# Ordering VectorE instructions against each other around its reused scratch: attention product halves, head sums, layer-norm statistics and RoPE temporaries

A Trainium2 kernel in raw Bass, reviewed for correctness before it was run.

## The reference

~~~python
import numpy as np
import jax
import jax.numpy as jnp
def _softmax(x, axis=-1):
    return jax.nn.softmax(x, axis=axis)
def _gelu(x):
    return jax.nn.gelu(x, approximate=True)
def _silu(x):
    return jax.nn.silu(x)
def _sigmoid(x):
    return jax.nn.sigmoid(x)
def _layernorm(x, axis=-1, eps=1e-05):
    m = jnp.mean(x, axis=axis, keepdims=True)
    v = jnp.var(x, axis=axis, keepdims=True)
    return (x - m) / jnp.sqrt(v + eps)
def _scatter_add(tgt, idx, src, axis=0):
    return tgt.at[idx].add(src)
def _segment_sum(src, seg, n):
    return jax.ops.segment_sum(src, seg, n)
kernel_name = 'mk_macaron_d1_jaxref_r4_000b4e'
def setup_inputs(seed: int=0):
    np.random.seed(seed)
    _w = jnp.asarray
    def _L0_attn_setup():
        import jax, jax.numpy as jnp
        import numpy as np
        B, S, HIDDEN, H = (4, 1024, 512, 16)
        HD = HIDDEN // H
        def apply_rope(x, inv_freq):
            seq_len = x.shape[1]
            t = jnp.arange(seq_len, dtype=jnp.float32)[:, None]
            angle = t * inv_freq[None, :]
            sin = jnp.sin(angle)[None, :, None, :]
            cos = jnp.cos(angle)[None, :, None, :]
            x1, x2 = (x[..., ::2], x[..., 1::2])
            return jnp.concatenate([x1 * cos - x2 * sin, x1 * sin + x2 * cos], axis=-1)
        key = jax.random.key(seed)
        ks = jax.random.split(key, 5)
        x = jax.random.normal(ks[0], (B, S, HIDDEN), dtype=jnp.float32)
        scale = 1.0 / np.sqrt(HIDDEN)
        wq = jax.random.normal(ks[1], (HIDDEN, HIDDEN), dtype=jnp.float32) * scale
        wk = jax.random.normal(ks[2], (HIDDEN, HIDDEN), dtype=jnp.float32) * scale
        wv = jax.random.normal(ks[3], (HIDDEN, HIDDEN), dtype=jnp.float32) * scale
        wo = jax.random.normal(ks[4], (HIDDEN, HIDDEN), dtype=jnp.float32) * scale
        inv_freq = (1.0 / 10000.0 ** (np.arange(0, HD, 2, dtype=np.float32) / HD)).astype(np.float32)
        inv_freq = jnp.asarray(inv_freq)
        return {'x': x, 'wq': wq, 'wk': wk, 'wv': wv, 'wo': wo, 'inv_freq': inv_freq}
    _L0_attn_in = _L0_attn_setup()
    def _L0_ffn_setup():
        import jax, jax.numpy as jnp
        import numpy as np
        B, S, D, H = (4, 512, 512, 2048)
        def fwht(x):
            orig_shape = x.shape
            n = orig_shape[-1]
            x = x.reshape(-1, n)
            h = 1
            while h < n:
                xb = x.reshape(-1, n // (2 * h), 2, h)
                a = xb[:, :, 0, :]
                b = xb[:, :, 1, :]
                x = jnp.stack([a + b, a - b], axis=2).reshape(-1, n)
                h *= 2
            scale = jnp.asarray(1.0 / np.sqrt(n), dtype=x.dtype)
            return (x * scale).reshape(orig_shape)
        key = jax.random.key(seed)
        kx, k1, k2, k3 = jax.random.split(key, 4)
        x = jax.random.normal(kx, (B, S, D), dtype=jnp.float32)
        W1 = jax.random.normal(k1, (H, D), dtype=jnp.float32) * (1.0 / np.sqrt(D))
        W2 = jax.random.normal(k2, (D, H), dtype=jnp.float32) * (1.0 / np.sqrt(H))
        W3 = jax.random.normal(k3, (H, D), dtype=jnp.float32) * (1.0 / np.sqrt(D))
        return {'x': x, 'W1': W1, 'W2': W2, 'W3': W3}
    _L0_ffn_in = _L0_ffn_setup()
    _d = {'L0_attn_x': _L0_attn_in['x'], 'L0_attn_wq': _L0_attn_in['wq'], 'L0_attn_wk': _L0_attn_in['wk'], 'L0_attn_wv': _L0_attn_in['wv'], 'L0_attn_wo': _L0_attn_in['wo'], 'L0_attn_inv_freq': _L0_attn_in['inv_freq'], 'L0_ffn_W1': _L0_ffn_in['W1'], 'L0_ffn_W2': _L0_ffn_in['W2'], 'L0_ffn_W3': _L0_ffn_in['W3']}
    _x0 = _d['L0_attn_x']
    _d['L0_attn_x'] = jax.random.normal(jax.random.fold_in(jax.random.key(seed), 1), (4, 1024, 512), dtype=_x0.dtype)
    del _x0
    return _d
def reference(L0_attn_x, L0_attn_wq, L0_attn_wk, L0_attn_wv, L0_attn_wo, L0_attn_inv_freq, L0_ffn_W1, L0_ffn_W2, L0_ffn_W3):
    def _L0_attn_ref(x, wq, wk, wv, wo, inv_freq):
        import jax, jax.numpy as jnp
        import numpy as np
        B, S, HIDDEN, H = (4, 1024, 512, 16)
        HD = HIDDEN // H
        def apply_rope(x, inv_freq):
            seq_len = x.shape[1]
            t = jnp.arange(seq_len, dtype=jnp.float32)[:, None]
            angle = t * inv_freq[None, :]
            sin = jnp.sin(angle)[None, :, None, :]
            cos = jnp.cos(angle)[None, :, None, :]
            x1, x2 = (x[..., ::2], x[..., 1::2])
            return jnp.concatenate([x1 * cos - x2 * sin, x1 * sin + x2 * cos], axis=-1)
        b, s, _ = x.shape
        q = (x @ wq.T).reshape(b, s, H, HD)
        k = (x @ wk.T).reshape(b, s, H, HD)
        v = (x @ wv.T).reshape(b, s, H, HD)
        q = apply_rope(q, inv_freq)
        k = apply_rope(k, inv_freq)
        scores = jnp.einsum('bshd,bstd->bsht', q, k) / jnp.sqrt(jnp.float32(HD))
        weights = jax.nn.softmax(scores, axis=-1)
        attn = jnp.einsum('bsht,bstd->bshd', weights, v)
        attn = attn.reshape(b, s, HIDDEN)
        return attn @ wo.T
    def _L0_ffn_ref(x, W1, W2, W3):
        import jax, jax.numpy as jnp
        import numpy as np
        B, S, D, H = (4, 512, 512, 2048)
        def fwht(x):
            orig_shape = x.shape
            n = orig_shape[-1]
            x = x.reshape(-1, n)
            h = 1
            while h < n:
                xb = x.reshape(-1, n // (2 * h), 2, h)
                a = xb[:, :, 0, :]
                b = xb[:, :, 1, :]
                x = jnp.stack([a + b, a - b], axis=2).reshape(-1, n)
                h *= 2
            scale = jnp.asarray(1.0 / np.sqrt(n), dtype=x.dtype)
            return (x * scale).reshape(orig_shape)
        up_gate = jnp.einsum('bsd,hd->bsh', x, W1)
        up_lin = jnp.einsum('bsd,hd->bsh', x, W3)
        hidden = jax.nn.silu(up_gate) * up_lin
        hidden = fwht(hidden)
        out = jnp.einsum('bsh,dh->bsd', hidden, W2)
        return out
    x = L0_attn_x
    x = x + 0.5 * _L0_ffn_ref(_layernorm(x, axis=-1), L0_ffn_W1, L0_ffn_W2, L0_ffn_W3)
    x = x + _L0_attn_ref(_layernorm(x, axis=-1), L0_attn_wq, L0_attn_wk, L0_attn_wv, L0_attn_wo, L0_attn_inv_freq)
    x = x + 0.5 * _L0_ffn_ref(_layernorm(x, axis=-1), L0_ffn_W1, L0_ffn_W2, L0_ffn_W3)
    return x
_drawn_inputs = setup_inputs
def setup_inputs(seed=0):
    import zlib
    import numpy as np
    out = dict(_drawn_inputs(seed))
    spreads = {}
    factors = {}
    for name, (base, spread) in spreads.items():
        noise = np.random.default_rng([zlib.crc32(name.encode()), seed]).standard_normal(out[name].shape)
        drawn = base * np.exp(spread * noise) if base else spread * noise
        out[name] = jnp.asarray(drawn.astype(out[name].dtype))
    for name, factor in factors.items():
        out[name] = (out[name] * factor).astype(out[name].dtype)
    return out
~~~

## The kernel before

This version failed with a data race:

~~~text
RaceCondition: Single-core race (core 0)
WRITE(prod) without proper synchronization with prior op READ(prod) which is DVE instruction #177, but this WRITE is only synchronized with DVE instructions through #176.
Prior Instruction I-3502 : DVE TensorReduce wait:S[s_dve]>=58 out=[dt.float32@scores_set:[[256, 128], [1, 32]]] in=[dt.float32@prod_set:[[2048, 128], [32, 32], [1, 32]]] op=AluOpType.add axis=AxisListType.X  update:S[s_dve]++1
Current Instruction I-3505 : DVE TensorTensor out=[dt.float32@prod_set:[[2048, 128], [1, 1024]]] in=[dt.float32@tok_set+128:[[8192, 128], [32, 2], [0, 16], [1, 32]], dt.float32@tok_set+512:[[8192, 128], [0, 2], [1, 512]]] op=AluOpType.mult  update:S[s_dve]++1
~~~

~~~python
from contextlib import ExitStack
import numpy as np
import concourse.bass as bass
from concourse import mybir
FP32 = mybir.dt.float32
FP32R = mybir.dt.float32r
ALU = mybir.AluOpType
ACT = mybir.ActivationFunctionType
AX = mybir.AxisListType
B, S, D, HID = 4, 1024, 512, 2048
HEADS = 16
HD = D // HEADS
NF = HD // 2
P = 128
TOK = 512
TILES = B * S // TOK
SUBS = TOK // P
KT = D // P
HT = HID // P
POS = S // P
EPS = 1e-5
DOWN_SCALE = 0.5 / float(np.sqrt(HID))
SCORE_SCALE = 1.0 / float(np.sqrt(HD))
Q, K, V, O = range(4)
ADDS_TILE = 4
class Count:
    def __init__(self, sem):
        self.sem, self.start, self.k = sem, 0, 0
    def mark(self, ins):
        ins.then_inc(self.sem, 1)
        self.k += 1
        return self.start + self.k
def wide(ap, dim, n):
    shape = list(ap.shape)
    shape[dim] = n
    return ap.broadcast_to(shape)
def build(nc, x, up_raw, w2t, attn_raw, inv_freq, hadamard, identity, out):
    ctx = ExitStack()
    with ctx:
        def sb(name, shape, dt=FP32):
            return ctx.enter_context(nc.sbuf_tensor(name, shape, dt))
        def sem(name):
            return ctx.enter_context(nc.semaphore(name))
        up_pairs = nc.dram_tensor("up_pairs", [HT, P, 2 * 2 * KT * P], FP32).ap()
        down_pairs = nc.dram_tensor("down_pairs", [HT, P, 2 * D], FP32).ap()
        w_attn = sb("w_attn", [P, 4, 2, KT, D], FP32R)
        w_up = sb("w_up", [P, 2, 2, 2, KT, P], FP32R)
        w_down = sb("w_down", [P, 2, 2, D], FP32R)
        xt = [sb(f"xt{i}", [P, 2, KT, TOK], FP32R) for i in range(2)]
        hid = sb("hid", [P, 2, 2, TOK], FP32R)
        gated = sb("gated", [P, 2, TOK])
        x_in = sb("x_in", [P, SUBS, D])
        x_mid = sb("x_mid", [P, SUBS, D])
        x_out = sb("x_out", [P, SUBS, D])
        tok = sb("tok", [P, 4 * SUBS, D])
        prod = sb("prod", [P, 2, 2 * HEADS * HD])
        scores = sb("scores", [P, HEADS, HEADS])
        head_max = sb("head_max", [P, HEADS])
        head_sum = sb("head_sum", [P, HEADS])
        cos_t = sb("cos_t", [P, TILES * SUBS, NF])
        sin_t = sb("sin_t", [P, TILES * SUBS, NF])
        ident = sb("ident", [P, P])
        hada = sb("hada", [P, P])
        freq = sb("freq", [P, NF])
        stats = sb("stats", [P, SUBS, 6])
        mean_var = sb("mean_var", [P, SUBS, 2])
        rstd = sb("rstd", [P, SUBS])
        eps = sb("eps", [P, SUBS])
        mixed = sb("mixed", [P, HEADS, HD])
        carrier = sb("carrier", [P, 2])
        minus_half = sb("minus_half", [P, SUBS])
        acc = ctx.enter_context(nc.psum_tensor("acc", [P, SUBS, TOK], FP32))
        gu = ctx.enter_context(nc.psum_tensor("gu", [P, 4, TOK], FP32))
        s_const = sem("s_const")
        s_w2 = sem("s_w2")
        s_x = sem("s_x")
        s_attn_raw = [sem(f"s_attn_raw{m}") for m in range(4)]
        s_up_raw = [sem(f"s_up_raw{i}") for i in range(2)]
        s_up_loaded = [sem(f"s_up_loaded{i}") for i in range(2)]
        s_down_loaded = [sem(f"s_down_loaded{i}") for i in range(2)]
        s_up_stored = [sem(f"s_up_stored{i}") for i in range(2)]
        s_down_stored = [sem(f"s_down_stored{i}") for i in range(2)]
        s_out_stored = sem("s_out_stored")
        s_tabs = sem("s_tabs")
        s_trig = sem("s_trig")
        s_angle = sem("s_angle")
        s_fwht = sem("s_fwht")
        s_had_ps = sem("s_had_ps")
        s_down_hi = sem("s_down_hi")
        s_down_lo = sem("s_down_lo")
        s_up_hi = sem("s_up_hi")
        s_up_lo = sem("s_up_lo")
        s_wattn = sem("s_wattn")
        s_up_done = sem("s_up_done")
        s_silu = sem("s_silu")
        s_h = sem("s_h")
        s_hid_hi = sem("s_hid_hi")
        s_hid_lo = sem("s_hid_lo")
        s_down_done = sem("s_down_done")
        s_added = sem("s_added")
        s_var = sem("s_var")
        s_eps = sem("s_eps")
        s_rstd = sem("s_rstd")
        s_ln = sem("s_ln")
        s_xt_ps = sem("s_xt_ps")
        s_xt_hi = sem("s_xt_hi")
        s_xt_lo = sem("s_xt_lo")
        s_wo = sem("s_wo")
        s_x2 = sem("s_x2")
        s_mid = sem("s_mid")
        s_qk = sem("s_qk")
        s_rope = sem("s_rope")
        s_v_ps = sem("s_v_ps")
        s_v = sem("s_v")
        s_shift = sem("s_shift")
        s_exp = sem("s_exp")
        s_attn = sem("s_attn")
        s_dve = sem("s_dve")
        s_pool = sem("s_pool")
        block = ctx.enter_context(nc.Block())
        LAST = TILES - 1
        x_v = x.rearrange("(i s p) d -> i p s d", p=P, s=SUBS)
        out_v = out.rearrange("(i s p) d -> i p s d", p=P, s=SUBS)
        @block.sync
        def _(sp):
            def up_slot(u):
                return w_up[:, u].rearrange("p a b c d -> p (a b c d)").bitcast(FP32)
            def down_slot(u):
                return w_down[:, u].rearrange("p a n -> p (a n)").bitcast(FP32)
            def slab(pairs, j):
                return pairs[bass.ds(j, 1)].rearrange("o p n -> p (o n)")
            sp.dma_start(tok[:], w2t.rearrange("a p n -> p a n")).then_inc(s_w2, 16)
            sp.dma_start(hada[:], hadamard).then_inc(s_const, 16)
            sp.dma_start(ident[:], identity).then_inc(s_const, 16)
            sp.dma_start(freq[:], wide(inv_freq.rearrange("(a f) -> a f", a=1), 0, P)).then_inc(s_const, 16)
            sp.dma_start(x_in[:], x_v[0]).then_inc(s_x, 16)
            for j in range(2):
                sp.dma_start(prod[:, j, :], up_raw[j]).then_inc(s_up_raw[j], 16)
            for a in range(HT):
                sp.wait_ge(s_down_hi, a + 1)
                sp.wait_ge(s_down_lo, a + 1)
                sp.dma_start(down_pairs[a], down_slot(a % 2)).then_inc(s_down_stored[a % 2], 16)
            for u in range(2):
                sp.wait_ge(s_down_stored[u], 8 * HT)
            for m in range(4):
                sp.dma_start(tok[:, 4 * m:4 * m + 4, :], attn_raw[m]).then_inc(s_attn_raw[m], 16)
            for j in range(2):
                sp.dma_start(down_slot(j), down_pairs[j]).then_inc(s_down_loaded[j], 16)
            with sp.Fori(0, HT // 2 - 1) as jj:
                for u in range(2):
                    sp.wait_ge(s_up_hi, 2 * jj + u + 1)
                    sp.wait_ge(s_up_lo, 2 * jj + u + 1)
                    sp.dma_start(slab(up_pairs, 2 * jj + u), up_slot(u)).then_inc(s_up_stored[u], 16)
                    sp.dma_start(prod[:, u, :],
                                 slab(up_raw, 2 * jj + u + 2)).then_inc(s_up_raw[u], 16)
                    sp.wait_ge(s_down_done, 2 * jj + u + 1)
                    sp.dma_start(down_slot(u), slab(down_pairs, 2 * jj + u + 2)).then_inc(s_down_loaded[u], 16)
            for u in range(2):
                j = HT - 2 + u
                sp.wait_ge(s_up_hi, j + 1)
                sp.wait_ge(s_up_lo, j + 1)
                sp.dma_start(up_pairs[j], up_slot(u)).then_inc(s_up_stored[u], 16)
            for u in range(2):
                sp.wait_ge(s_up_stored[u], 8 * HT)
            def load_up(j, u):
                sp.dma_start(up_slot(u), slab(up_pairs, j)).then_inc(s_up_loaded[u], 16)
            def load_down(j, u):
                sp.dma_start(down_slot(u), slab(down_pairs, j)).then_inc(s_down_loaded[u], 16)
            def weights(b):
                with sp.Fori(0, HT // 2) as jj:
                    for u in range(2):
                        sp.wait_ge(s_up_done, HT * b + 2 * jj + u - 1)
                        load_up(2 * jj + u, u)
                        sp.wait_ge(s_down_done, HT * b + 2 * jj + u - 1)
                        load_down(2 * jj + u, u)
            sp.wait_ge(s_mid, 1)
            sp.dma_start(x_in[:], x_v[1]).then_inc(s_x, 16)
            def iteration(i, last):
                weights(2 * i - 1)
                if not last:
                    sp.wait_ge(s_mid, i + 1)
                    sp.dma_start(x_in[:].rearrange("p s d -> p s d"),
                                 x_v[bass.ds(i + 1, 1)].rearrange("o p s d -> p (o s) d")).then_inc(s_x, 16)
                weights(2 * i)
                sp.wait_ge(s_added, SUBS * (2 * i + 1))
                sp.dma_start(out_v[bass.ds(i - 1, 1)].rearrange("o p s d -> p (o s) d"), x_out[:]).then_inc(s_out_stored, 16)
            with sp.Fori(1, LAST) as i:
                iteration(i, False)
            iteration(LAST, True)
            weights(2 * TILES - 1)
            sp.wait_ge(s_added, SUBS * 2 * TILES)
            sp.dma_start(out_v[LAST], x_out[:]).then_inc(s_out_stored, 16)
            sp.wait_ge(s_out_stored, 16 * TILES)
        @block.tensor
        def _(pe):
            def products(o, w_hi, w_lo, m_hi, m_lo, first, last):
                nc.tensor.matmul(o, w_hi, m_hi, start=first, stop=False)
                nc.tensor.matmul(o, w_hi, m_lo, start=False, stop=False)
                return nc.tensor.matmul(o, w_lo, m_hi, start=False, stop=last)
            def up(n, u, X):
                for w in range(2):
                    for k in range(KT):
                        ins = products(gu[:, 2 * u + w, :], w_up[:, u, 0, w, k, :], w_up[:, u, 1, w, k, :],
                                       X[:, 0, k, :], X[:, 1, k, :], k == 0, k == KT - 1)
                ins.then_inc(s_up_done, 1)
            def down(n, u, first, last):
                pe.wait_ge(s_hid_lo, n + 1)
                for s in range(SUBS):
                    ins = products(acc[:, s, :], hid[:, u, 0, s * P:(s + 1) * P], hid[:, u, 1, s * P:(s + 1) * P],
                                   w_down[:, u, 0, :], w_down[:, u, 1, :], first, last)
                ins.then_inc(s_down_done, 1)
            def transposes(src, bank, ks):
                for k in ks:
                    for s in range(SUBS):
                        ins = nc.tensor.transpose(bank[:, k, s * P:(s + 1) * P], tok[:, src(s), k * P:(k + 1) * P], ident[:])
                    ins.then_inc(s_xt_ps, 1)
            def ffn(b, X, build, before_build=None, src=None, first_block=False):
                n0 = HT * b
                def slabs(j, jj, u, kind):
                    if kind == "up":
                        if first_block:
                            pe.wait_ge(s_up_hi, j + 1)
                            pe.wait_ge(s_up_lo, j + 1)
                        else:
                            pe.wait_ge(s_up_loaded[u], 16 * (HT // 2 * (b - 1) + jj + 1))
                    else:
                        pe.wait_ge(s_down_loaded[u], 16 * (HT // 2 * b + jj + 1))
                slabs(0, 0, 0, "up")
                up(n0, 0, X)
                slabs(1, 0, 1, "up")
                up(n0 + 1, 1, X)
                if not first_block:
                    pe.wait_ge(s_added, SUBS * b)
                else:
                    pe.wait_ge(s_down_lo, HT)
                    pe.wait_ge(s_down_hi, HT)
                slabs(0, 0, 0, "down")
                down(n0, 0, True, False)
                with pe.Fori(1, HT // 2) as jj:
                    for u in range(2):
                        slabs(2 * jj + u, jj, u, "up")
                        pe.wait_ge(s_h, n0 + 2 * jj + u - 1)
                        up(n0 + 2 * jj + u, u, X)
                        v = 1 - u
                        slabs(2 * jj + u - 1, jj - v, v, "down")
                        down(n0 + 2 * jj + u - 1, v, False, False)
                if build:
                    before_build()
                    pe.wait_ge(s_h, n0 + HT - 1)
                    transposes(src, gu, (0, 1))
                    pe.wait_ge(s_h, n0 + HT)
                    transposes(src, gu, (2, 3))
                slabs(HT - 1, HT // 2 - 1, 1, "down")
                down(n0 + HT - 1, 1, False, True)
            def project(m, o, X, s):
                for k in range(KT):
                    ins = products(o, X[:, 0, k, s * P:(s + 1) * P], X[:, 1, k, s * P:(s + 1) * P],
                                   w_attn[:, m, 0, k, :], w_attn[:, m, 1, k, :], k == 0, k == KT - 1)
                return ins
            def qkv(i, X, ln, build, first):
                pe.wait_ge(s_xt_lo, 4 * (build + 1))
                for s in range(SUBS):
                    if s < 2:
                        if not first:
                            pe.wait_ge(s_x2, SUBS * (i - 1) + 2 * s + 2)
                    else:
                        pe.wait_ge(s_rope, SUBS * i + s - 1)
                    for m in (Q, K):
                        ins = project(m, gu[:, 2 * (s % 2) + m, :], X, s)
                    ins.then_inc(s_qk, 1)
                    if s == 1 and not first:
                        pe.wait_ge(s_ln, ln + 1)
                        transposes(lambda t: 12 + t, acc, range(KT))
                for s in range(SUBS):
                    pe.wait_ge(s_rope, SUBS * i + s // 2 + 3)
                    project(V, gu[:, s, :], X, s).then_inc(s_v_ps, 1)
            pe.wait_ge(s_const, 48)
            pe.wait_ge(s_fwht, 1)
            for a in range(HT):
                if a >= 4:
                    pe.wait_ge(s_down_hi, a - 3)
                    pe.wait_ge(s_down_lo, a - 3)
                nc.tensor.matmul(acc[:, a % 4, :], hada[:], tok[:, a, :], start=True, stop=True).then_inc(s_had_ps, 1)
            pe.wait_ge(s_ln, 1)
            for k in range(KT):
                for s in range(SUBS):
                    ins = nc.tensor.transpose(gu[:, k, s * P:(s + 1) * P], x_mid[:, s, k * P:(k + 1) * P], ident[:])
                ins.then_inc(s_xt_ps, 1)
            pe.wait_ge(s_xt_lo, 4)
            ffn(0, xt[0], False, first_block=True)
            pe.wait_ge(s_ln, 2)
            transposes(lambda s: 12 + s, acc, range(KT))
            pe.wait_ge(s_wattn, 4)
            qkv(0, xt[0], None, 1, True)
            pe.wait_ge(s_ln, 3)
            pe.wait_ge(s_v, SUBS)
            transposes(lambda s: 12 + s, gu, range(KT))
            def wo(i, build):
                pe.wait_ge(s_xt_lo, 4 * (build + 1))
                for s in range(SUBS):
                    project(O, gu[:, s, :], xt[1], s).then_inc(s_wo, 1)
            def iteration(i, last):
                e, l = 3 + 4 * (i - 1), 3 + 3 * (i - 1)
                pe.wait_ge(s_xt_lo, 4 * e)
                ffn(2 * i - 1, xt[0], True, lambda: pe.wait_ge(s_attn, SUBS * i), lambda s: 2 * s)
                wo(i, e)
                pe.wait_ge(s_ln, l + 1)
                transposes(lambda s: 12 + s, acc, range(KT))
                qkv(i, xt[0], l + 1, e + 1, False)
                pe.wait_ge(s_xt_lo, 4 * (e + 3))
                pe.wait_ge(s_v, SUBS * (i + 1))
                ffn(2 * i, xt[1], not last, lambda: pe.wait_ge(s_ln, l + 3), lambda s: 12 + s)
            with pe.Fori(1, LAST) as i:
                iteration(i, False)
            iteration(LAST, True)
            e, l = 3 + 4 * LAST - 1, 3 + 3 * LAST - 1
            pe.wait_ge(s_attn, SUBS * TILES)
            pe.wait_ge(s_h, HT * (2 * TILES - 1))
            transposes(lambda s: 2 * s, gu, range(KT))
            wo(TILES, e)
            pe.wait_ge(s_ln, l + 1)
            pe.wait_ge(s_added, SUBS * (2 * TILES - 1))
            transposes(lambda s: 12 + s, acc, range(KT))
            pe.wait_ge(s_xt_lo, 4 * (e + 2))
            pe.wait_ge(s_x2, SUBS * TILES)
            ffn(2 * TILES - 1, xt[1], False)
        @block.scalar
        def _(act):
            def silu(n, u, wait):
                act.wait_ge(s_up_done, n + 1)
                if wait:
                    act.wait_ge(s_hid_lo, n - 1)
                nc.scalar.activation(gated[:, u, :], gu[:, 2 * u, :], ACT.Silu).then_inc(s_silu, 1)
            def hid_high(n, u, wait):
                act.wait_ge(s_h, n + 1)
                if wait:
                    act.wait_ge(s_down_done, n - 1)
                nc.scalar.activation(hid[:, u, 0, :], gated[:, u, :], ACT.Copy).then_inc(s_hid_hi, 1)
            def xt_high(X, bank, build):
                for k in range(KT):
                    act.wait_ge(s_xt_ps, 4 * build + k + 1)
                    nc.scalar.activation(X[:, 0, k, :], bank[:, k, :], ACT.Copy).then_inc(s_xt_hi, 1)
            def ffn(b, attention):
                n0 = HT * b
                if attention is None:
                    with act.Fori(0, HT // 2) as jj:
                        for u in range(2):
                            silu(n0 + 2 * jj + u, u, True)
                            hid_high(n0 + 2 * jj + u, u, True)
                else:
                    with act.Fori(0, 2) as h:
                        for j in range(HT // 2):
                            silu(n0 + 8 * h + j, j % 2, True)
                            hid_high(n0 + 8 * h + j, j % 2, True)
                            if j == HT // 4:
                                exp(attention + h)
            def exp(c):
                act.wait_ge(s_shift, c + 1)
                nc.scalar.activation(scores[:], scores[:], ACT.Exp, scale=SCORE_SCALE).then_inc(s_exp, 1)
            act.wait_ge(s_angle, 1)
            nc.scalar.activation(sin_t[:, 0:POS], sin_t[:, 0:POS], ACT.Sin).then_inc(s_trig, 1)
            nc.scalar.activation(cos_t[:, 0:POS], cos_t[:, 0:POS], ACT.Sin).then_inc(s_trig, 1)
            act.wait_ge(s_trig, 2)
            for r in range(1, B):
                nc.scalar.activation(sin_t[:, r * POS:(r + 1) * POS], sin_t[:, 0:POS], ACT.Copy).then_inc(s_trig, 1)
                nc.scalar.activation(cos_t[:, r * POS:(r + 1) * POS], cos_t[:, 0:POS], ACT.Copy).then_inc(s_trig, 1)
            for a in range(HT):
                act.wait_ge(s_had_ps, a + 1)
                if a >= 2:
                    act.wait_ge(s_down_stored[a % 2], 16 * (a // 2))
                nc.scalar.activation(w_down[:, a % 2, 0, :], acc[:, a % 4, :], ACT.Copy, scale=DOWN_SCALE).then_inc(s_down_hi, 1)
            xt_high(xt[0], gu, 0)
            def up_high(n, jj, u, wait):
                act.wait_ge(s_up_raw[u], 16 * (jj + 1))
                if wait:
                    act.wait_ge(s_up_done, n - 1)
                    act.wait_ge(s_up_stored[u], 16 * jj)
                nc.scalar.activation(w_up[:, u, 0].rearrange("p a b c -> p (a b c)"), prod[:, u, :], ACT.Copy).then_inc(s_up_hi, 1)
            up_high(0, 0, 0, False)
            up_high(1, 0, 1, False)
            for u in range(2):
                silu(u, u, False)
                hid_high(u, u, False)
            with act.Fori(1, HT // 2) as jj:
                for u in range(2):
                    up_high(2 * jj + u, jj, u, True)
                    silu(2 * jj + u, u, True)
                    hid_high(2 * jj + u, u, True)
            def move_x(i):
                act.wait_ge(s_added, SUBS * (2 * i) if not isinstance(i, int) or i > 0 else SUBS)
                act.wait_ge(s_ln, 3 + 3 * (i - 1) + 1 if not isinstance(i, int) or i > 0 else 2)
                if not isinstance(i, int) or i > 0:
                    act.wait_ge(s_x2, SUBS * i)
                nc.scalar.activation(x_mid[:], x_in[:], ACT.Copy).then_inc(s_mid, 1)
            def values(i):
                for s in range(SUBS):
                    act.wait_ge(s_v_ps, SUBS * i + s + 1)
                    nc.scalar.activation(tok[:, 8 + s, :], gu[:, s, :], ACT.Copy).then_inc(s_v, 1)
            xt_high(xt[0], acc, 1)
            move_x(0)
            values(0)
            xt_high(xt[0], gu, 2)
            for c in range(2):
                exp(c)
            def iteration(i, last):
                e = 3 + 4 * (i - 1)
                ffn(2 * i - 1, SUBS * (i - 1) + 2)
                xt_high(xt[1], gu, e)
                xt_high(xt[0], acc, e + 1)
                move_x(i)
                xt_high(xt[1], acc, e + 2)
                values(i)
                ffn(2 * i, SUBS * i)
                if not last:
                    xt_high(xt[0], gu, e + 3)
            with act.Fori(1, LAST) as i:
                iteration(i, False)
            iteration(LAST, True)
            for c in (SUBS * TILES - 2, SUBS * TILES - 1):
                exp(c)
            e = 3 + 4 * LAST - 1
            xt_high(xt[1], gu, e)
            xt_high(xt[1], acc, e + 1)
            ffn(2 * TILES - 1, None)
        @block.gpsimd
        def _(pool):
            nc.gpsimd.memset(minus_half[:], -0.5).then_inc(s_tabs, 1)
            nc.gpsimd.memset(eps[:], EPS).then_inc(s_tabs, 1)
            nc.gpsimd.iota(scores[:].rearrange("p a b -> p (a b)")[:, 0:POS], pattern=[[P, POS]], base=0,
                           channel_multiplier=1, allow_small_or_imprecise_dtypes=True).then_inc(s_tabs, 1)
            pool.wait_ge(s_tabs, 3)
            def inverse_root(l):
                pool.wait_ge(s_var, l + 1)
                nc.gpsimd.tensor_tensor(rstd[:], mean_var[:, :, 1], eps[:], ALU.add).then_inc(s_eps, 1)
                pool.wait_ge(s_eps, l + 1)
                nc.gpsimd.tensor_tensor(rstd[:], rstd[:], minus_half[:], ALU.pow).then_inc(s_rstd, 1)
            inverse_root(0)
            for m in range(4):
                pool.wait_ge(s_attn_raw[m], 16)
                raw = tok[:, 4 * m:4 * m + 4, :]
                nc.gpsimd.tensor_copy(w_attn[:, m, 0], raw).then_inc(s_pool, 1)
                pool.wait_ge(s_pool, m + 1)
                nc.gpsimd.tensor_tensor(w_attn[:, m, 1], raw, w_attn[:, m, 0].bitcast(FP32), ALU.subtract).then_inc(s_wattn, 1)
            with pool.Fori(1, 3 + 3 * LAST) as l:
                inverse_root(l)
        @block.vector
        def _(dve):
            chain = Count(s_dve)
            def link(ins):
                dve.wait_ge(s_dve, chain.mark(ins))
            def carry(sem, value):
                dve.wait_ge(sem, value)
                nc.vector.tensor_copy(carrier[:, 1:2], carrier[:, 0:1])
            def h_and_low(n, u, wait, between, wait_dve=True):
                dve.wait_ge(s_silu, n + 1)
                nc.vector.tensor_tensor(gated[:, u, :], gated[:, u, :], gu[:, 2 * u + 1, :], ALU.mult).then_inc(s_h, 1)
                between()
                dve.wait_ge(s_hid_hi, n + 1)
                nc.vector.tensor_tensor(hid[:, u, 1, :], gated[:, u, :], hid[:, u, 0, :].bitcast(FP32), ALU.subtract)\
                    .then_inc(s_hid_lo, 1)
            def xt_low(X, bank, build):
                for k in range(KT):
                    dve.wait_ge(s_xt_hi, 4 * build + k + 1)
                    nc.vector.tensor_tensor(X[:, 1, k, :], bank[:, k, :], X[:, 0, k, :].bitcast(FP32), ALU.subtract)\
                        .then_inc(s_xt_lo, 1)
            def layer_norm(src, dst, l):
                for s in range(SUBS):
                    at = chain.mark(nc.vector.bn_stats(stats[:, s, :], src[:, s, :]))
                carry(s_dve, at)
                for s in range(SUBS):
                    ins = nc.vector.bn_aggr(mean_var[:, s, :], stats[:, s, :])
                ins.then_inc(s_var, 1)
                dve.wait_ge(s_rstd, l + 1)
                for s in range(SUBS):
                    ins = nc.vector.tensor_scalar(dst(s), src[:, s, :], mean_var[:, s, 0:1], rstd[:, s:s + 1],
                                                  ALU.subtract, ALU.mult)
                ins.then_inc(s_ln, 1)
            def add_sums(b, src, dst):
                dve.wait_ge(s_down_done, HT * (b + 1))
                for s in range(SUBS):
                    ins = nc.vector.tensor_tensor(dst[:, s, :], src[:, s, :], acc[:, s, :], ALU.add)
                    ins.then_inc(s_added, 1)
            def heads(ap):
                return ap.rearrange("p (h d) -> p h d", h=HEADS)
            def tok_at(slot):
                if isinstance(slot, int):
                    return heads(tok[:, slot, :])
                return tok[:, bass.ds(slot, 1), :].rearrange("p o (h d) -> p (o h) d", h=HEADS)
            def qk_piece(s, g, half):
                q, k = tok_at(2 * s), tok_at(2 * s + 1)
                o = prod[:, half, :].rearrange("p (h t d) -> p h t d", h=2, t=HEADS)
                return nc.vector.tensor_tensor(
                    o, wide(q[:, 2 * g:2 * g + 2, None, :], 2, HEADS), wide(k[:, None, :, :], 1, 2), ALU.mult)
            def pv_piece(s, g, half):
                v = tok_at(8 + s)
                o = prod[:, half, :].rearrange("p (h d t) -> p h d t", h=2, d=HD)
                return nc.vector.tensor_tensor(
                    o, wide(scores[:, 2 * g:2 * g + 2, None, :], 2, HD),
                    wide(v.rearrange("p t d -> p d t")[:, None, :, :], 1, 2), ALU.mult)
            def qk_sum(g, half):
                return nc.vector.tensor_reduce(scores[:, 2 * g:2 * g + 2, :],
                                               prod[:, half, :].rearrange("p (h t d) -> p h t d", h=2, t=HEADS), AX.X, ALU.add)
            def pv_sum(s, g, half):
                return nc.vector.tensor_reduce(mixed[:, 2 * g:2 * g + 2, :],
                                               prod[:, half, :].rearrange("p (h d t) -> p h d t", h=2, d=HD), AX.X, ALU.add)
            def shift(last_sum, c):
                dve.wait_ge(s_dve, last_sum)
                link(nc.vector.tensor_reduce(head_max[:], scores[:], AX.X, ALU.max))
                nc.vector.tensor_tensor(scores[:], scores[:], wide(head_max[:, :, None], 2, HEADS), ALU.subtract)\
                    .then_inc(s_shift, 1)
            def row_sums(c):
                dve.wait_ge(s_exp, c + 1)
                link(nc.vector.tensor_reduce(head_sum[:], scores[:], AX.X, ALU.add))
                chain.mark(nc.vector.reciprocal(head_sum[:], head_sum[:]))
            PIECES = HEADS // 2
            CHAIN_SUB = 4 * PIECES + 3
            def attention_sub(s, c, step):
                for j in range(HT // 2):
                    g = 2 * (j % 4)
                    at = []
                    piece = qk_piece if j < 4 else pv_piece
                    def first():
                        at.append(chain.mark(piece(s, g, 0)))
                    if j == HT // 4:
                        step(j, lambda: None)
                        row_sums(c)
                        first()
                    else:
                        step(j, first)
                    at.append(chain.mark(piece(s, g + 1, 1)))
                    for half in range(2):
                        dve.wait_ge(s_dve, at[half])
                        done = chain.mark(qk_sum(g + half, half) if j < 4 else pv_sum(s, g + half, half))
                    if j == HT // 4 - 1:
                        shift(done, c)
                    if j == HT // 2 - 1:
                        dve.wait_ge(s_dve, done)
                        nc.vector.tensor_tensor(tok_at(2 * s), mixed[:], wide(head_sum[:, :, None], 2, HD),
                                                ALU.mult).then_inc(s_attn, 1)
            def ffn(b, subs, c):
                n0 = HT * b
                if subs is None:
                    with dve.Fori(0, HT // 2) as jj:
                        for u in range(2):
                            h_and_low(n0 + 2 * jj + u, u, True, lambda: None)
                    return
                start = chain.start + chain.k
                with dve.Fori(0, 2) as h:
                    chain.start, chain.k = start + CHAIN_SUB * h, 0
                    attention_sub(h + subs, c + h, lambda j, between: h_and_low(n0 + 8 * h + j, j % 2, True, between))
                    assert chain.k == CHAIN_SUB, chain.k
                chain.start, chain.k = start + 2 * CHAIN_SUB, 0
            def rope(i, s):
                dve.wait_ge(s_qk, SUBS * i + s + 1)
                src = gu[:, 2 * (s % 2):2 * (s % 2) + 2, :].rearrange("p m (h f e) -> p (m h) f e", h=HEADS, e=2)
                x1, x2 = src[:, :, :, 0], src[:, :, :, 1]
                dst = tok[:, 2 * s:2 * s + 2, :].rearrange("p m (h e f) -> p (m h) e f", h=HEADS, e=2)
                def table(t):
                    if isinstance(i, int):
                        a = t[:, SUBS * i + s:SUBS * i + s + 1, :]
                    else:
                        a = t[:, bass.ds(SUBS * i + s, 1), :]
                    return wide(a, 1, 2 * HEADS)
                def tmp(r, part):
                    return prod[:, r, :].rearrange("p (e h f) -> p e h f", e=2, h=2 * HEADS)[:, part]
                at = []
                for r, part, a, t in ((0, 0, x1, cos_t), (0, 1, x2, sin_t), (1, 0, x1, sin_t), (1, 1, x2, cos_t)):
                    ins = nc.vector.tensor_tensor(tmp(r, part), a, table(t), ALU.mult)
                    at.append(chain.mark(ins))
                dve.wait_ge(s_dve, at[1])
                nc.vector.tensor_tensor(dst[:, :, 0, :], tmp(0, 0), tmp(0, 1), ALU.subtract)
                dve.wait_ge(s_dve, at[3])
                link(nc.vector.tensor_tensor(dst[:, :, 1, :], tmp(1, 0), tmp(1, 1), ALU.add))
                nc.vector.tensor_copy(carrier[:, 1:2], carrier[:, 0:1]).then_inc(s_rope, 1)
            link(nc.vector.memset(carrier[:], 0.0))
            dve.wait_ge(s_x, 16)
            layer_norm(x_in, lambda s: x_mid[:, s, :], 0)
            dve.wait_ge(s_const, 48)
            dve.wait_ge(s_tabs, 3)
            pos = scores[:].rearrange("p a b -> p (a b)")[:, 0:POS]
            angle = gated[:, 0, 0:POS * NF].rearrange("p (a b) -> p a b", a=POS)
            turns = gated[:, 1, 0:POS * NF].rearrange("p (a b) -> p a b", a=POS)
            link(nc.vector.tensor_tensor(angle, wide(pos[:, :, None], 2, NF), wide(freq[:, None, :], 1, POS), ALU.mult))
            MAGIC = 1.5 * 2.0 ** 23
            TWO_PI = 2.0 * np.pi
            C1 = 6.28125
            C2 = float(np.float32(np.round((TWO_PI - C1) * 2.0 ** 21) / 2.0 ** 21))
            C3 = float(np.float32(TWO_PI - C1 - C2))
            LIMIT = float(np.float32(3.1415925))
            for table, quarter in ((sin_t, 0.0), (cos_t, 0.25)):
                r = table[:, 0:POS]
                link(nc.vector.tensor_scalar(turns, angle, float(1.0 / TWO_PI), quarter, ALU.mult, ALU.add))
                link(nc.vector.tensor_scalar(turns, turns, MAGIC, None, ALU.add))
                link(nc.vector.tensor_scalar(turns, turns, MAGIC, None, ALU.subtract))
                link(nc.vector.scalar_tensor_tensor(r, turns, -C1, angle, ALU.mult, ALU.add))
                link(nc.vector.scalar_tensor_tensor(r, turns, -C2, r, ALU.mult, ALU.add))
                link(nc.vector.scalar_tensor_tensor(r, turns, -C3, r, ALU.mult, ALU.add))
                if quarter:
                    link(nc.vector.tensor_scalar(r, r, float(np.pi / 2), None, ALU.add))
                link(nc.vector.tensor_scalar(r, r, LIMIT, -LIMIT, ALU.min, ALU.max))
            nc.vector.tensor_copy(carrier[:, 1:2], carrier[:, 0:1]).then_inc(s_angle, 1)
            dve.wait_ge(s_w2, 16)
            for st in (1, 2, 4, 8):
                v = tok[:].rearrange("p (g e t) n -> p g e (t n)", e=2, t=st)
                a, b = v[:, :, 0, :], v[:, :, 1, :]
                link(nc.vector.tensor_tensor(b, a, b, ALU.subtract))
                link(nc.vector.scalar_tensor_tensor(a, a, 2.0, b, ALU.mult, ALU.subtract))
            nc.vector.tensor_copy(carrier[:, 1:2], carrier[:, 0:1]).then_inc(s_fwht, 1)
            for a in range(HT):
                dve.wait_ge(s_down_hi, a + 1)
                nc.vector.scalar_tensor_tensor(w_down[:, a % 2, 1, :], acc[:, a % 4, :], DOWN_SCALE,
                                               w_down[:, a % 2, 0, :].bitcast(FP32), ALU.mult, ALU.subtract).then_inc(s_down_lo, 1)
            xt_low(xt[0], gu, 0)
            def up_low(n, u):
                dve.wait_ge(s_up_hi, n + 1)
                nc.vector.tensor_tensor(w_up[:, u, 1].rearrange("p a b c -> p (a b c)"), prod[:, u, :],
                                        w_up[:, u, 0].rearrange("p a b c -> p (a b c)").bitcast(FP32), ALU.subtract).then_inc(s_up_lo, 1)
            up_low(0, 0)
            up_low(1, 1)
            for u in range(2):
                h_and_low(u, u, False, lambda: None)
            with dve.Fori(1, HT // 2) as jj:
                for u in range(2):
                    up_low(2 * jj + u, u)
                    h_and_low(2 * jj + u, u, True, lambda: None)
            normed = lambda s: tok[:, 12 + s, :]
            dve.wait_ge(s_wattn, 4)
            add_sums(0, x_in, x_in)
            dve.wait_ge(s_added, SUBS)
            layer_norm(x_in, normed, 1)
            xt_low(xt[0], acc, 1)
            dve.wait_ge(s_trig, 2 * B)
            for s in range(SUBS):
                rope(0, s)
            dve.wait_ge(s_x, 32)
            layer_norm(x_in, normed, 2)
            xt_low(xt[0], gu, 2)
            dve.wait_ge(s_v, SUBS)
            for s in range(2):
                attention_sub(s, s, lambda j, between: between())
            def after_attention(i, l):
                if not (isinstance(i, int) and i == 0):
                    dve.wait_ge(s_mid, i)
                for s in range(SUBS):
                    dve.wait_ge(s_wo, SUBS * (i - 1) + s + 1)
                    nc.vector.tensor_tensor(x_out[:, s, :], x_mid[:, s, :], gu[:, s, :], ALU.add).then_inc(s_x2, 1)
                dve.wait_ge(s_x2, SUBS * i)
                layer_norm(x_out, normed, l)
            def iteration(i, last):
                e, l = 3 + 4 * (i - 1), 3 + 3 * (i - 1)
                ffn(2 * i - 1, 2, SUBS * (i - 1) + 2)
                xt_low(xt[1], gu, e)
                add_sums(2 * i - 1, x_in, x_in)
                dve.wait_ge(s_added, SUBS * 2 * i)
                layer_norm(x_in, normed, l)
                xt_low(xt[0], acc, e + 1)
                dve.wait_ge(s_out_stored, 16 * (i - 1))
                after_attention(i, l + 1)
                rope(i, 0)
                rope(i, 1)
                xt_low(xt[1], acc, e + 2)
                rope(i, 2)
                rope(i, 3)
                if not last:
                    dve.wait_ge(s_x, 16 * (i + 2))
                    layer_norm(x_in, normed, l + 2)
                carry(s_v, SUBS * (i + 1))
                ffn(2 * i, 0, SUBS * i)
                if not last:
                    xt_low(xt[0], gu, e + 3)
                add_sums(2 * i, x_out, x_out)
            start = chain.start + chain.k
            PER = 3 * SUBS + 4 * CHAIN_SUB + 5 * SUBS
            with dve.Fori(1, LAST) as i:
                chain.start, chain.k = start + PER * (i - 1), 0
                iteration(i, False)
            chain.start, chain.k = start + PER * (LAST - 1), 0
            iteration(LAST, True)
            for s in range(2, SUBS):
                attention_sub(s, SUBS * LAST + s, lambda j, between: between())
            e, l = 3 + 4 * LAST - 1, 3 + 3 * LAST - 1
            xt_low(xt[1], gu, e)
            dve.wait_ge(s_out_stored, 16 * LAST)
            after_attention(TILES, l)
            xt_low(xt[1], acc, e + 1)
            ffn(2 * TILES - 1, None, None)
            add_sums(2 * TILES - 1, x_out, x_out)
def hadamard_128():
    h = np.ones((1, 1), np.float32)
    while h.shape[0] < P:
        h = np.block([[h, h], [h, -h]]).astype(np.float32)
    return h
def kernel(L0_attn_x, L0_attn_wq, L0_attn_wk, L0_attn_wv, L0_attn_wo, L0_attn_inv_freq, L0_ffn_W1, L0_ffn_W2, L0_ffn_W3):
    import concourse.bacc as bacc
    from concourse.bass_utils import run_bass_kernel_spmd
    def contraction_major(w, n):
        return np.asarray(w).reshape(-1, n, KT, P).transpose(0, 3, 2, 1)
    w1, w3 = contraction_major(L0_ffn_W1, P), contraction_major(L0_ffn_W3, P)
    arrays = {
        "x": np.asarray(L0_attn_x).reshape(B * S, D),
        "up_raw": np.stack([w1, w3], axis=2).reshape(HT, P, 2 * KT * P),
        "w2t": np.asarray(L0_ffn_W2).T.reshape(HT, P, D),
        "attn_raw": np.stack([contraction_major(w, D)[0] for w in (L0_attn_wq, L0_attn_wk, L0_attn_wv, L0_attn_wo)]),
        "inv_freq": np.asarray(L0_attn_inv_freq),
        "hadamard": hadamard_128(),
        "identity": np.eye(P, dtype=np.float32),
    }
    arrays = {name: np.ascontiguousarray(a) for name, a in arrays.items()}
    nc = bacc.Bacc("TRN2", target_bir_lowering=False, num_devices=1)
    aps = [nc.dram_tensor(name, a.shape, FP32, kind="ExternalInput").ap() for name, a in arrays.items()]
    out = nc.dram_tensor("out", (B * S, D), FP32, kind="ExternalOutput").ap()
    build(nc, *aps, out)
    r = run_bass_kernel_spmd(nc, [arrays], core_ids=[0])
    return r.results[0]["out"].reshape(B, S, D)
~~~

## The change

The change gives VectorE explicit semaphore waits before it reuses scratch that its own earlier instructions read. In `attention_sub` a `free` pair remembers the reduce that last read each half of `prod`, and the next product into that half waits for it. `rope` waits for everything counted on `s_dve` so far before it overwrites `prod`, and `row_sums` waits for the previous sub-tile's `s_attn` before it rewrites `head_sum`. `layer_norm` additionally waits on `s_ln` for the preceding normalisation before `bn_aggr` replaces `mean_var`.

~~~diff
--- before.py
+++ after.py
@@ -462,12 +462,16 @@
                 for k in range(KT):
                     dve.wait_ge(s_xt_hi, 4 * build + k + 1)
                     nc.vector.tensor_tensor(X[:, 1, k, :], bank[:, k, :], X[:, 0, k, :].bitcast(FP32), ALU.subtract)\
                         .then_inc(s_xt_lo, 1)
+            def l_is_later(l):
+                return not isinstance(l, int) or l > 0
             def layer_norm(src, dst, l):
                 for s in range(SUBS):
                     at = chain.mark(nc.vector.bn_stats(stats[:, s, :], src[:, s, :]))
                 carry(s_dve, at)
+                if l_is_later(l):
+                    carry(s_ln, l)
                 for s in range(SUBS):
                     ins = nc.vector.bn_aggr(mean_var[:, s, :], stats[:, s, :])
                 ins.then_inc(s_var, 1)
                 dve.wait_ge(s_rstd, l + 1)
@@ -509,29 +513,33 @@
                 nc.vector.tensor_tensor(scores[:], scores[:], wide(head_max[:, :, None], 2, HEADS), ALU.subtract)\
                     .then_inc(s_shift, 1)
             def row_sums(c):
                 dve.wait_ge(s_exp, c + 1)
+                dve.wait_ge(s_attn, c)
                 link(nc.vector.tensor_reduce(head_sum[:], scores[:], AX.X, ALU.add))
                 chain.mark(nc.vector.reciprocal(head_sum[:], head_sum[:]))
             PIECES = HEADS // 2
             CHAIN_SUB = 4 * PIECES + 3
             def attention_sub(s, c, step):
+                free = [chain.start + chain.k] * 2
                 for j in range(HT // 2):
                     g = 2 * (j % 4)
                     at = []
                     piece = qk_piece if j < 4 else pv_piece
                     def first():
+                        dve.wait_ge(s_dve, free[0])
                         at.append(chain.mark(piece(s, g, 0)))
                     if j == HT // 4:
                         step(j, lambda: None)
                         row_sums(c)
                         first()
                     else:
                         step(j, first)
+                    dve.wait_ge(s_dve, free[1])
                     at.append(chain.mark(piece(s, g + 1, 1)))
                     for half in range(2):
                         dve.wait_ge(s_dve, at[half])
-                        done = chain.mark(qk_sum(g + half, half) if j < 4 else pv_sum(s, g + half, half))
+                        done = free[half] = chain.mark(qk_sum(g + half, half) if j < 4 else pv_sum(s, g + half, half))
                     if j == HT // 4 - 1:
                         shift(done, c)
                     if j == HT // 2 - 1:
                         dve.wait_ge(s_dve, done)
@@ -562,8 +570,9 @@
                         a = t[:, bass.ds(SUBS * i + s, 1), :]
                     return wide(a, 1, 2 * HEADS)
                 def tmp(r, part):
                     return prod[:, r, :].rearrange("p (e h f) -> p e h f", e=2, h=2 * HEADS)[:, part]
+                dve.wait_ge(s_dve, chain.start + chain.k)
                 at = []
                 for r, part, a, t in ((0, 0, x1, cos_t), (0, 1, x2, sin_t), (1, 0, x1, sin_t), (1, 1, x2, cos_t)):
                     ins = nc.vector.tensor_tensor(tmp(r, part), a, table(t), ALU.mult)
                     at.append(chain.mark(ins))
~~~

## The check

The check is the build for the chip, then a run in the instruction-level simulator with its race detector on. The run must end, and the outputs must be finite and agree with the reference within bounds. The ways it can end:

A. it passes
B. a data race: two accesses to the same memory (SBUF, PSUM or DRAM) that nothing orders, a PSUM bank conflict among them
C. a semaphore race: a wait that different increments can meet, or an increment or clear that is not ordered with a wait and can change what the wait sees
D. deadlock or hang: instructions wait on each other for ever, whether the build finds the cycle, the simulator stops, or the run times out
E. NaN or inf turns up in an output or on the way
F. wrong values: finite, but they differ from the reference by more than the check allows
G. a read of memory that was never written or still holds another tile's data, or an access out of bounds
H. the build refuses the kernel: no space, an operand or instruction that the hardware rules do not allow, or a check of the builder such as low-precision accumulation
I. the chip stops the program with an error

## The review, before the run

The reported error sets the standard. Two VectorE instructions in program order do not count as ordered. The writer must have waited, directly or through other engines' waits, on a semaphore raised by the earlier access or by a later VectorE instruction, or an explicit drain must stand between the two.

**`prod` in attention.** This is the reported fault, and it is closed.
- `first()` now waits `free[0]`, and the second piece waits `free[1]`. Both are set by `done = free[half] = chain.mark(...)`.
- The initial value `chain.start + chain.k` covers the previous sub-tile's sums.

**`prod` in rope.** `dve.wait_ge(s_dve, chain.start + chain.k)` covers every counted reader. Successive ropes were already joined by the `link` on the add.

**Counts on `s_dve`.** The change adds no marks.
- `CHAIN_SUB` is 8·4 + 1 + 2 = 35.
- `PER` is 12 + 140 + 20 = 172: three layer norms of four marks, four sub-tiles, and four ropes of five.
- Each new wait names a value already issued on the same engine, so none can hang.

**`head_sum`, `mixed`, `head_max`, `scores`.**
- `dve.wait_ge(s_attn, c)` is exact. Sub-tiles run with c = 0, 1, then 2, 3, 4, 5 and so on to 31, one `s_attn` each.
- That wait also protects `mixed`, whose first new write comes after `row_sums`.
- `head_max` is covered through `s_shift` and `s_exp`.
- `scores` is covered because each sum waits for its own piece.

**`s_ln` values.** With TILES = 8, the layer norms run l = 0..22 and the tail uses l = 23. `wait_ge(s_ln, l)` asks for l earlier norms, all already issued, so it cannot block.

**`carrier`.** This place deserves the least trust. `carry` is a wait plus a real write, `nc.vector.tensor_copy(carrier[:, 1:2], carrier[:, 0:1])`. For l ≥ 1, `layer_norm` now runs two of them back to back:

`carry(s_dve, at)`
`carry(s_ln, l)`

- Call the first copy #n. It waits for the last `bn_stats`, #n-1. It raises no semaphore.
- The second copy, #n+1, writes the same `carrier[:, 1:2]`. Its wait, `s_ln >= l`, was met by the previous norm's last `tensor_scalar`, far before #n.
- VectorE is therefore synchronised only through #n-1 when #n+1 writes bytes that #n wrote. That is a write after a write with nothing between.

In the earlier code, every pair of `carrier` writes had a wait in between that covered the first:
- `link` separates the copies in rope.
- `s_rstd` separates the copy in a norm from a following `carry(s_v, ...)`.
- `s_rope`, through PE and ACT, leads to `s_v` in the last iteration.

So the earlier run gives no sign that an unordered pair is accepted. A detector that rejects write-after-read on VectorE is very likely to reject write-after-write too. The first occurrence is `layer_norm(x_in, normed, 1)`, before any attention code runs.

The added carry also looks unnecessary. Between consecutive norms there is always an `xt_low`, whose `s_xt_hi` comes from ACT after PE waited on `s_ln`. A bare `dve.wait_ge(s_ln, l)` would have had no such hazard.

**Other paths checked.**
- `gated` and `hid`: ACT waits `s_hid_lo` n-1 and `s_down_done` n-1, which match reuse two slabs later.
- `gu`: `up` waits `s_h` n-1. Transposes 0,1 and 2,3 wait for the matching slabs. `s_v`, `s_x2` and `s_xt_lo` guard the block starts.
- `acc`: `s_added` precedes the first `down`, and `s_xt_lo` precedes reuse after transposes.
- `x_in`, `x_mid`, `x_out`: `s_mid`, `s_x2` and `s_out_stored` line up for i = 1..7.
- Weight slots: waits of HT·b + 2jj + u − 1 match reuse two slabs later.
- Progress: PE waits for `s_attn` only after `down` of slab 14, and VectorE can finish slab 15 without anything later from PE. No cycle was found.
- Uninitialised reads: `carrier` is memset first, and `prod` and `scores` are written before use.
- Numerics: the high/low split products are unchanged.

Chances: A 10%, B 81%, C 2%, D 2%, E 1%, F 2%, G 0.5%, H 1%, I 0.5%.

Forecast: B.

## The result

The version failed with a data race.

~~~text
RaceCondition: Single-core race (core 0)
WRITE(carrier) without proper synchronization with prior op WRITE(carrier) which is DVE instruction #117, but this WRITE is only synchronized with DVE instructions through #116.
Prior Instruction I-3411 : DVE TensorCopy wait:S[s_dve]>=33 out=[dt.float32@carrier_set+1:[[2, 128], [1, 1]]] in=[dt.float32@carrier_set:[[2, 128], [1, 1]]] 
Current Instruction I-3413 : DVE TensorCopy wait:S[s_ln]>=1 out=[dt.float32@carrier_set+1:[[2, 128], [1, 1]]] in=[dt.float32@carrier_set:[[2, 128], [1, 1]]] 
~~~

## The repair

A later version passed the same check. Against the failing version:

~~~diff
--- before.py
+++ after.py
@@ -67,7 +67,7 @@
         rstd = sb("rstd", [P, SUBS])
         eps = sb("eps", [P, SUBS])
         mixed = sb("mixed", [P, HEADS, HD])
-        carrier = sb("carrier", [P, 2])
+        carrier = sb("carrier", [P, 64])
         minus_half = sb("minus_half", [P, SUBS])
         acc = ctx.enter_context(nc.psum_tensor("acc", [P, SUBS, TOK], FP32))
         gu = ctx.enter_context(nc.psum_tensor("gu", [P, 4, TOK], FP32))
@@ -448,9 +448,13 @@
             chain = Count(s_dve)
             def link(ins):
                 dve.wait_ge(s_dve, chain.mark(ins))
+            places = iter(range(1, 64))
+            def small_copy():
+                at = next(places)
+                return nc.vector.tensor_copy(carrier[:, at:at + 1], carrier[:, 0:1])
             def carry(sem, value):
                 dve.wait_ge(sem, value)
-                nc.vector.tensor_copy(carrier[:, 1:2], carrier[:, 0:1])
+                small_copy()
             def h_and_low(n, u, wait, between, wait_dve=True):
                 dve.wait_ge(s_silu, n + 1)
                 nc.vector.tensor_tensor(gated[:, u, :], gated[:, u, :], gu[:, 2 * u + 1, :], ALU.mult).then_inc(s_h, 1)
@@ -580,8 +584,8 @@
                 nc.vector.tensor_tensor(dst[:, :, 0, :], tmp(0, 0), tmp(0, 1), ALU.subtract)
                 dve.wait_ge(s_dve, at[3])
                 link(nc.vector.tensor_tensor(dst[:, :, 1, :], tmp(1, 0), tmp(1, 1), ALU.add))
-                nc.vector.tensor_copy(carrier[:, 1:2], carrier[:, 0:1]).then_inc(s_rope, 1)
-            link(nc.vector.memset(carrier[:], 0.0))
+                small_copy().then_inc(s_rope, 1)
+            link(nc.vector.memset(carrier[:, 0:1], 0.0))
             dve.wait_ge(s_x, 16)
             layer_norm(x_in, lambda s: x_mid[:, s, :], 0)
             dve.wait_ge(s_const, 48)
@@ -607,14 +611,14 @@
                 if quarter:
                     link(nc.vector.tensor_scalar(r, r, float(np.pi / 2), None, ALU.add))
                 link(nc.vector.tensor_scalar(r, r, LIMIT, -LIMIT, ALU.min, ALU.max))
-            nc.vector.tensor_copy(carrier[:, 1:2], carrier[:, 0:1]).then_inc(s_angle, 1)
+            small_copy().then_inc(s_angle, 1)
             dve.wait_ge(s_w2, 16)
             for st in (1, 2, 4, 8):
                 v = tok[:].rearrange("p (g e t) n -> p g e (t n)", e=2, t=st)
                 a, b = v[:, :, 0, :], v[:, :, 1, :]
                 link(nc.vector.tensor_tensor(b, a, b, ALU.subtract))
                 link(nc.vector.scalar_tensor_tensor(a, a, 2.0, b, ALU.mult, ALU.subtract))
-            nc.vector.tensor_copy(carrier[:, 1:2], carrier[:, 0:1]).then_inc(s_fwht, 1)
+            small_copy().then_inc(s_fwht, 1)
             for a in range(HT):
                 dve.wait_ge(s_down_hi, a + 1)
                 nc.vector.scalar_tensor_tensor(w_down[:, a % 2, 1, :], acc[:, a % 4, :], DOWN_SCALE,
~~~

## Which parts matter

Each of these was run through the same check:

- only the part of the repair at lines 70 to 70 (from `carrier = sb("carrier", [P, 2])`) of the failing version: failed with a data race, as before
- only the part of the repair at lines 451 to 453 (from `def carry(sem, value):`) of the failing version: was refused by the build ("IndexError: slice (Some(2), Some(3), None) for dimension 1 is out of range [0, 2] for [128, 2] /   line 643, in _: layer_norm(x_in, normed, 1) /   line 475, in layer_norm: carry(s_dve, at)")
- the repair without its part at lines 70 to 70 (from `carrier = sb("carrier", [P, 2])`) of the failing version: was refused by the build ("IndexError: slice (Some(2), Some(3), None) for dimension 1 is out of range [0, 2] for [128, 2] /   line 725, in kernel: build(nc, *aps, out) /   line 446, in build: @block.vector")
- the repair without its part at lines 583 to 584 (from `nc.vector.tensor_copy(carrier[:, 1:2], carrier[:, 0:1]).then_inc(s_rop`) of the failing version: passed the check
- the repair without its part at lines 610 to 610 (from `nc.vector.tensor_copy(carrier[:, 1:2], carrier[:, 0:1]).then_inc(s_ang`) of the failing version: passed the check
- the repair without its part at lines 617 to 617 (from `nc.vector.tensor_copy(carrier[:, 1:2], carrier[:, 0:1]).then_inc(s_fwh`) of the failing version: passed the check

## Why

The fault is in `layer_norm`. The change put a second carry directly behind the first:

`carry(s_dve, at)`
`if l_is_later(l):`
`carry(s_ln, l)`

Each `carry` is a wait followed by `nc.vector.tensor_copy(carrier[:, 1:2], carrier[:, 0:1])`. Both copies therefore write the same column of `carrier`, and the first raises no semaphore.

The numbers in the message pick out the place.
- Before the norm with l = 1, `s_dve` has been marked 1 time by the memset, 4 by norm 0, and 1 by the angle product.
- The sine table adds 7, the cosine table 8, and the four Hadamard stages 2 each, which makes 29.
- The four `bn_stats` of norm 1 bring it to 33, and the prior instruction carries `wait:S[s_dve]>=33`. It is the first copy of `layer_norm(x_in, normed, 1)`.
- The current instruction carries `wait:S[s_ln]>=1`, which is `carry(s_ln, 1)`.

The first copy is DVE instruction #117. Its own wait covers everything through the last `bn_stats`, which is #116. The second copy's wait was met by the last `tensor_scalar` of norm 0, far earlier, so it adds nothing newer. VectorE is still synchronised only through #116 when it rewrites bytes that #117 wrote. Program order between two VectorE instructions like these does not count as order for this detector. Norm 0 escapes because `l_is_later(0)` is false.

Two parts of the repair remove the race, and they work together.
- `small_copy` takes a fresh column from `places = iter(range(1, 64))` at each traced call, and `carry` uses it. The two copies in a norm then write different bytes.
- `carrier = sb("carrier", [P, 64])` provides the columns.

The runs of parts bear this out. Widening alone gave the same data race, since both copies still used column 1. The new `carry` alone was refused with the printed `IndexError`: norm 0 took column 1, and norm 1 asked for column 2 of a two-column tile. The rest of the repair without the widening was refused as well. By count of the code there are 33 traced calls, so 63 columns suffice.

Three other parts are not needed one at a time. The repair passed without the `s_rope` copy and memset lines, without the `s_angle` line, and without the `s_fwht` line. Those copies already had covering waits between them and their neighbours. Leaving out all three at once was not run.

The repair is a cure of the conflict: no two unordered writes now share bytes, and both waits stay. The conflict itself carried no data. Both copies write the zero held in column 0, and no line reads column 1.

A smaller repair would replace `carry(s_ln, l)` with `dve.wait_ge(s_ln, l)`, which writes nothing (not run). The guard may not be needed at all. The version before the change passed norms 1 and 2 without it and failed only later, in attention. By the code, an `xt_low` between consecutive norms waits on `s_xt_hi`, which ACT raises after PE has waited on `s_ln`. Dropping the guard from this version was not run.

The repaired version keeps the new waits in `attention_sub`, `row_sums` and `rope`, so they do no harm. Which of those the check requires, beyond the `prod` reuse the earlier message named, is not settled.

## On a chip

By the code it would do no harm: both copies write 0.0 from `carrier[:, 0:1]`, and nothing reads `carrier[:, 1:2]`, so either order leaves the same bytes. The Trainium skill's VectorE page measures stale data for same-engine reads after writes without a semaphore, but it shows nothing for two writes of equal data.

## The review in hindsight

The review was right on letter, place and mechanism. The deciding step was to treat `carry` as a write as well as a wait: "The second copy, #n+1, writes the same `carrier[:, 1:2]`. Its wait, `s_ln >= l`, was met by the previous norm's last `tensor_scalar`, far before #n." The message repeats that arithmetic with #117 and #116. The review also named the first occurrence, `layer_norm(x_in, normed, 1)`.

A second good step was to go through the older pairs of `carrier` writes and find a covering wait in each. That kept the earlier run's silence about `carrier` from being read as permission.

Its remark that the added carry looks unnecessary could have been firmer. The earlier run had already passed norms 1 and 2 without that carry, and its message came later, in attention.

## What to carry to other kernels

When a change adds a call to a helper that both waits and executes a small instruction, check the helper's own writes as strictly as the buffers it guards. Two calls in a row that write one scratch column are an unordered write after a write, unless the second call's wait covers the first call's instruction. A wait met by an older event orders nothing that was issued since. If each call is given its own column, size the tile for all traced calls, because the build refuses a column past the end.
